# A change to a kernel

A Trainium2 kernel in raw Bass. Each change is traced through the code before it is run; then its result is given, and at the end why.

## The inputs

From the reference program:

~~~python
kernel_name = 'mk_xattn_ffn_d2_seqx_r8_d050d2'
~~~

The reference program's inputs, by name, type and shape:

~~~text
x: float32 [16, 128, 128]
ctx_1024: float32 [16, 128, 128]
fside_BxSx4_0: float32 [16, 128, 4]
L0_xattn_Wq: float32 [1024, 128]
L0_xattn_bq: float32 [1024]
L0_xattn_Wk: float32 [1024, 128]
L0_xattn_bk: float32 [1024]
L0_xattn_Wv: float32 [1024, 128]
L0_xattn_bv: float32 [1024]
L0_xattn_Wo: float32 [128, 1024]
L0_xattn_bo: float32 [128]
L0_xattn_Wg: float32 [16, 8]
L0_xattn_bg: float32 [16]
L0_ffn_w1: float32 [512, 128]
L0_ffn_b1: float32 [512]
L0_ffn_w2: float32 [128, 512]
L0_ffn_b2: float32 [128]
L1_xattn_igate_kernel: float32 [384, 8]
L1_xattn_igate_bias: float32 [8]
L1_xattn_fgate_kernel: float32 [384, 8]
L1_xattn_fgate_bias: float32 [8]
L1_ffn_router_w: float32 [128, 16]
L1_ffn_gate_w: float32 [16, 128, 64]
L1_ffn_up_w: float32 [16, 128, 64]
L1_ffn_down_w: float32 [16, 64, 128]
L1_ffn_shared_gate_w: float32 [128, 128]
L1_ffn_shared_up_w: float32 [128, 128]
L1_ffn_shared_down_w: float32 [128, 128]
~~~

## The kernel

This version passes the check below. Parts that the changes do not touch are left out, as marked.

~~~python
from contextlib import ExitStack
import math
import concourse.bass as bass
from concourse import mybir
F32 = mybir.dt.float32
BF16 = mybir.dt.bfloat16
F16 = mybir.dt.float16
ALU = mybir.AluOpType
ACT = mybir.ActivationFunctionType
AX = mybir.AxisListType
P = 128
B = 16
H0 = 16
DK = 64
HD = H0 * DK
CH = HD // P
HG = 4
UN = H0 // HG
NG = 4
SIDES = 2
# ... lines 21 to 43 left out
W_UP = 64.0
G_UP = 4096.0
EXP_LN = "natural_log_exp_and_others"
NSPLIT = 3
def after(eng, sem, value):
    if isinstance(value, int) and value <= 0:
        return
    eng.wait_ge(sem, value)
class Order:
    def __init__(self, sem):
        self.eng, self.sem, self.n = None, sem, 0
# ... lines 55 to 76 left out
def build(nc, T, out, stage):
    ctx = ExitStack()
    with ctx:
        def sb(name, shape, dt=F32, where=ctx):
            return where.enter_context(nc.sbuf_tensor(name, shape, dt))
        x_sb = sb("x_sb", [P, B, P])
# ... lines 83 to 98 left out
        later = dict(
# ... lines 100 to 120 left out
            q_ready=ctx.enter_context(nc.semaphore("ffn_q_ready")),
# ... lines 122 to 149 left out
        else:
            s_out = ctx.enter_context(nc.semaphore("s_out"))
            with nc.Block() as block:
                @block.sync
                def _(sp):
                    sp.dma_start(out.rearrange("b s d -> s b d"), x_sb[:]).then_inc(s_out, 16)
                    sp.wait_ge(s_out, 16)
def attention_phases(nc, T, sb, scope, x_sb, ctx_sb, ctxT2, ident, identb, bnst, mv, rstd, later, steps):
    places = sb("places", [P, B + 1, P + 2 * NG], F32, scope)
# ... lines 159 to 165 stand in the diff
        biasT=sb("biasT", [P, 3 * CH], F32, scope),
        bo_row=sb("bo_row", [P, P], F32, scope),
        beta=places[:, :, 0:P],
        alpha=places[:, :, P:P + NG],
        gamma=places[:, :, P + NG:],
        least2=sb("least2", [P, 1], F32, scope),
        arg=sb("arg", [P, 2, NG, P], F32, scope),
# ... lines 173 to 175 left out
        emb2=sb("emb2", [P, 2, 2, NG, P], F16, scope),
        vx2=sb("vx2", [P, 2, 2, H0, DK + 1], F16, scope),
    )
    with ExitStack() as prep:
        prepare_phase(nc, T, sb, prep, x_sb, ctx_sb, ctxT2, ident, identb, bnst, mv, rstd, steps, **buf)
# ... lines 181 to 192 stand in the diff
    area = sb("area", [P, B, 2], F32, scope)
    repeat = sb("repeat", [P, NG, P], F32, scope)
    kinds = sb("kinds", [P, B, P], F32, scope)
    kind2 = sb("kind2", [P, 2], F32, scope)
# ... lines 197 to 231 left out
    psT = scope.enter_context(nc.psum_tensor("psT", [P, 3, 4, P], F32))
# ... lines 233 to 235 left out
        sem(n) for n in ("x_in", "ctx_in", "wo_in", "box_in", "wgh_in", "bias_in"))
# ... lines 237 to 239 left out
        sem(n) for n in ("lnshift_ready", "xn_dve", "xn_act", "xn_pool"))
    boxes_ready, repeat_ready, kinds_ready, beta_psum, beta_ready, picked_psum, picked_read, sizes_ready = (
        sem(n) for n in ("boxes_ready", "repeat_ready", "kinds_ready", "beta_psum", "beta_ready", "picked_psum", "picked_read", "sizes_ready"))
    tr_psum, hi_ready, lo_ready, wo_ready = sem("tr_psum"), sem("hi_ready"), sem("lo_ready"), sem("wo_ready")
    dist_ready, square_ready, clip_ready, log_ready, frac_ready, wave_ready, emb_hi, bias_psum, biasT_ready, bo_psum = (
        sem(n) for n in ("dist_ready", "square_ready", "clip_ready", "log_ready", "frac_ready", "wave_ready",
                         "emb_hi", "bias_psum", "biasT_ready", "bo_psum"))
    phase_ready, sizes_psum, angle_ready, rounds_ready, spin_ready, spin_floor, spin_hi_ready, spin2_ready = (
        sem(n) for n in ("phase_ready", "sizes_psum", "angle_ready", "rounds_ready", "spin_ready", "spin_floor",
                         "spin_hi_ready", "spin2_ready"))
    wider_ready, wider_psum, mix_read, mix2_ready, mixer_ready, spun_psum, spun_hi_ready, spun_ready, wgp_ready = (
        sem(n) for n in ("wider_ready", "wider_psum", "mix_read", "mix2_ready", "mixer_ready", "spun_psum",
                         "spun_hi_ready", "spun_ready", "wgp_ready"))
    XN_ACT, XN_POOL = 1, 1
    XN_DVE = 4 - XN_ACT - XN_POOL
# ... lines 255 to 260 stand in the diff
        return wT2[:, k, 0, 4 * half:4 * half + 4], wT2[:, k, 1, 4 * half:4 * half + 4], W_UP
    def flat(a):
        return a.rearrange("p g m -> p (g m)")
    picks = psA[:, 0:2].rearrange("p a (x t) -> p (a x) t", t=2)
# ... lines 265 to 273 left out
    with nc.Block() as block:
        @block.sync
        def _(sp):
            sp.dma_start(box[:], T["fside_BxSx4_0"].rearrange("b s c -> s b c")).then_inc(box_in, 16)
            sp.dma_start(x_sb[:], T["x"].rearrange("b s d -> s b d")).then_inc(x_in, 16)
# ... lines 279 to 283 left out
        def _(act):
# ... lines 285 to 289 left out
            nc.scalar.copy(half_of_kinds(0), columns_of_places()).then_inc(kinds_ready, 1)
            def beta_out(t):
                act.wait_ge(beta_psum, t + 1)
                nc.scalar.copy(beta[:, 4 * t:4 * t + 4], psB[:, t]).then_inc(beta_ready, 1)
            beta_out(0)
            act.wait_ge(sizes_psum, 1)
            nc.scalar.activation(angle[:], sizes_bank, ACT.Ln).then_inc(angle_ready, 1)
# ... lines 297 to 304 left out
            def evacuate(n):
                act.wait_ge(tr_psum, n + 1)
                hi, _, up = halves(n)
                nc.scalar.activation(hi, psT[:, n % 3], ACT.Copy, scale=up).then_inc(hi_ready, 1)
            def evacuate_wo(n):
                act.wait_ge(tr_psum, n + 1)
                nc.scalar.activation(woT[:, 4 * n - 56:4 * n - 52], psT[:, n % 3], ACT.Copy,
                                     scale=1.0 / W_UP).then_inc(wo_ready, 1)
# ... lines 313 to 324 left out
            nc.scalar.activation(arg[:], arg[:], ACT.Square).then_inc(square_ready, 1)
            evacuate(3)
            act.wait_ge(clip_ready, 1)
            nc.scalar.activation(arg[:], arg[:], ACT.Ln).then_inc(log_ready, 1)
            act.wait_ge(log_ready, 1)
            nc.scalar.activation(turns[:], arg[:], ACT.Copy, scale=CYCLES).then_inc(log_ready, 1)
            nc.scalar.preload_act_table(ACT.Sin)
            act.wait_ge(lnshift_ready, 1)
            for t in range(4):
                b = 4 * t + 3
                nc.scalar.activation(xn[:, b], x_sb[:, b], ACT.Identity, bias=lnshift[:, b:b + 1],
                                     scale=rstd[:, b:b + 1]).then_inc(xn_act, 1)
            evacuate(4)
            act.wait_ge(rounds_ready, 1)
            nc.scalar.activation(angle[:], rounds[:], ACT.Sin, scale=-TURN).then_inc(spin_ready, 1)
            evacuate(5)
            act.wait_ge(frac_ready, 1)
# ... lines 342 to 354 stand in the diff
        def _(pool):
            g = nc.gpsimd
            order = steps["pool"].on(pool)
            order.add(g.memset(ident[:], 0.0))
# ... lines 359 to 382 left out
            for t in range(4):
                b = 4 * t + 2
                g.tensor_scalar(xn[:, b], x_sb[:, b], mv[:, b, 0:1], rstd[:, b:b + 1],
                                ALU.subtract, ALU.mult).then_inc(xn_pool, 1)
# ... lines 387 to 399 left out
        def _(dve):
# ... lines 401 to 406 left out
            for z in range(SIDES):
                half = slice(z * P // SIDES, (z + 1) * P // SIDES)
# ... lines 409 to 495 left out
            def low_half(n):
                dve.wait_ge(hi_ready, n + 1)
                hi, lo, up = halves(n)
                v.scalar_tensor_tensor(out=lo, in0=psT[:, n % 3], scalar=up, in1=hi, op0=ALU.mult,
                                       op1=ALU.subtract).then_inc(lo_ready, 1)
# ... lines 501 to 508 left out
            v.scalar_tensor_tensor(out=flat(mix2[:]), in0=flat(mix_hi[:]), scalar=less_mix[:, 0:1],
                                   in1=flat(mix[:, 0]), op0=ALU.mult, op1=ALU.add).then_inc(mix2_ready, 1)
# ... lines 511 to 514 left out
            dve.wait_ge(square_ready, 1)
            v.tensor_scalar(arg[:], arg[:], least2[:, 0:1], None, ALU.max).then_inc(clip_ready, 1)
            dve.wait_ge(angle_ready, 2)
            order.then(v.tensor_scalar(rounds[:], turned[:], ROUND, None, ALU.add))
            v.scalar_tensor_tensor(out=rounds[:], in0=rounds[:], scalar=ROUND, in1=turned[:], op0=ALU.subtract,
                                   op1=ALU.subtract).then_inc(rounds_ready, 1)
# ... lines 521 to 525 left out
            v.scalar_tensor_tensor(out=flat(whole[:].rearrange("p b g m -> p (b g) m")),
                                   in0=flat(whole[:].rearrange("p b g m -> p (b g) m")), scalar=ROUND,
                                   in1=flat(turns[:].rearrange("p b g m -> p (b g) m")), op0=ALU.subtract,
                                   op1=ALU.subtract).then_inc(frac_ready, 1)
            for t in range(4):
                for b in range(4 * t, 4 * t + XN_DVE):
                    v.tensor_scalar(xn[:, b], x_sb[:, b], mv[:, b, 0:1], rstd[:, b:b + 1],
                                    ALU.subtract, ALU.mult).then_inc(xn_dve, 1)
            low_half(4)
            dve.wait_ge(spin_ready, 1)
            v.tensor_scalar(angle[:], angle[:], floor[:, 0:1], None, ALU.max).then_inc(spin_floor, 1)
            low_half(5)
            dve.wait_ge(spin_hi_ready, 1)
            v.scalar_tensor_tensor(out=spin2[:], in0=spin_hi[:], scalar=less_spin[:, 0:1], in1=angle[:],
# ... lines 540 to 546 stand in the diff
                    dve.wait_ge(bo_psum, 1)
                    order.add(v.tensor_tensor(bo_row[:], psA[:, 3], bo_in[:], ALU.add))
                dve.wait_ge(spun_hi_ready, c + 1)
                v.scalar_tensor_tensor(out=spun[:, :, 2 * c:2 * c + 2].rearrange("p j h n -> p j (h n)"),
# ... lines 551 to 554 left out
        def _(pe):
# ... lines 556 to 605 left out
            nc.tensor.transpose(psA[:, 3, 0:3 * CH], biases[:], ident[0:3 * CH, 0:3 * CH]).then_inc(bias_psum, 1)
# ... lines 607 to 636 left out
            for c in range(CH):
                mm = nc.tensor.matmul(psA[:, 3], biasT[:, 2 * CH + c:2 * CH + c + 1].to_broadcast([P, P]), woT[:, c],
                                      start=(c == 0), stop=(c == CH - 1))
            mm.then_inc(bo_psum, 1)
# ... lines 641 to 647 stand in the diff
    qT = sb("qT", [P, 2, CH, P], F32, scope)
    kT = sb("kT", [P, 2, CH, P], F32, scope)
    negmax = sb("negmax", [P, UN, HG], BF16, scope)
    prob = sb("prob", [P, 2, PAIR, P], F32, scope)
    gprob = sb("gprob", [P, 2, PAIR, P], F32, scope)
    gprob2 = sb("gprob2", [P, 2, 2, PAIR, P], F16, scope)
    rsum = sb("rsum", [P, 2, HG], F32, scope)
# ... lines 655 to 668 stand in the diff
    qp_psum, q_ready, kp_psum, k_ready, vp_psum, vhi_ready, v_ready = (
        sem(n) for n in ("qp_psum", "q_ready", "kp_psum", "k_ready", "vp_psum", "vhi_ready", "v_ready"))
# ... lines 671 to 678 stand in the diff
                         "geo_frac_ready"))
    wave_ready, emb_hi = sem("geo_wave_ready"), sem("geo_emb_hi")
    max_ready = sem("max_ready")
# ... lines 682 to 685 left out
    def heads(u):
        first = 2 * HG * (u // 2) + u % 2
# ... lines 688 to 692 left out
    def made(b):
        return not (isinstance(b, int) and b >= B)
    def flat(a):
        return a.rearrange("p g m -> p (g m)")
    def pair_flat(a):
        return a.rearrange("p b g m -> p (b g m)")
    with nc.Block() as block:
# ... lines 700 to 716 left out
        def _(pool):
            nc.clear_and_free_semaphores(steps["spent"])
            def gated():
                pool.sem_inc(pool_gate, 1)
            def low_emb(g, par):
                pool.wait_ge(emb_hi, g)
                gated()
                nc.gpsimd.tensor_tensor(emb2[:, par, 1], wave[:, par], emb2[:, par, 0],
                                        ALU.subtract).then_inc(emb_lo_odd if par else emb_lo_even, 2)
            def low_gprob(b, u):
                pool.wait_ge(gphi_ready, UN * b + u + 1)
                gated()
                pair, z = divmod(u, SIDES)
                nc.gpsimd.tensor_tensor(side(gprob2[:, pair, 1], z), side(gprob[:, pair], z),
                                        side(gprob2[:, pair, 0], z), ALU.subtract).then_inc(gplo_ready, 1)
# ... lines 732 to 735 left out
            def distance(g, par):
                after(pool, turns_ready, g - 3)
                after(pool, whole_ready, g - 3)
                after(pool, dist_ready, g - 2)
                gated()
                nc.gpsimd.tensor_copy(place_now[:], places[:, g]).then_inc(place_ready, 1)
                pool.wait_ge(place_ready, g - 1)
                gated()
                for n in range(NG):
                    ins = nc.gpsimd.tensor_scalar(arg[:, par, n], place_now[:, 0:P], place_now[:, P + n:P + n + 1],
                                                  place_now[:, P + NG + n:P + NG + n + 1], ALU.add, ALU.mult)
                ins.then_inc(dist_ready, 1)
            def square(g, par):
# ... lines 749 to 754 stand in the diff
                gated()
                nc.gpsimd.tensor_scalar(turns[:, par], arg[:, par], CYCLES, 0.0, ALU.mult,
                                        ALU.add).then_inc(turns_ready, 1)
            def spin_of(g, par):
                after(pool, geo_psum, UN * (g - 1))
                gated()
# ... lines 761 to 789 stand in the diff
            over_batches(nc.gpsimd, slots)
        @block.tensor
        def _(pe):
            mm_ = nc.tensor.matmul
            def upper(a):
                return a.bitcast(BF16).rearrange("p (n two) -> p n two", two=2)[:, :, 1]
            def rows_of(h):
                return slice(DK * (h % 2), DK * (h % 2) + DK)
# ... lines 798 to 805 left out
            def q_proj(b, half, into):
                transposed_proj(0, xT2, b, half, into, qp_psum)
            def k_proj(b, half, into):
                transposed_proj(1, ctxT2, b, half, into, kp_psum)
            def v_proj(b, half, into):
                for n, (x_part, w_part) in enumerate(((0, 0), (0, 1), (1, 0))):
                    mm = mm_(into[:], ctxT2[:, x_part, b], wT2[:, 2, w_part, 4 * half:4 * half + 4],
                             start=(n == 0), stop=(n == 2))
                mm.then_inc(vp_psum, 1)
            def maxima(par, pair):
                into = psM[pair]
# ... lines 817 to 829 left out
            def less_maxima(b, pair):
                for odd in range(2):
                    pe.wait_ge(negmax_ready, UN * b + 2 * pair + odd + 1)
                    for j in range(HG):
                        mm = mm_(psS[odd][:, j], negmax[:, 2 * pair + odd, j:j + 1].to_broadcast([P, P]), identb[:],
                                 start=False, stop=(j == HG - 1), skip_group_check=True)
                    mm.then_inc(score_psum, 1)
# ... lines 837 to 852 left out
            def pv(par, u):
                v = psV[:].rearrange("p a m -> p (a m)")
                for j, h in enumerate(heads(u)):
                    for p_part, v_part in ((0, 0), (0, 1), (1, 0)):
                        mm = mm_(v[:, j * (DK + 1):(j + 1) * (DK + 1)], gprob2[:, u // 2, p_part, HG * (u % 2) + j],
                                 vx2[:, par, v_part, h], start=(j == 0 and p_part + v_part == 0),
                                 stop=(j == HG - 1 and p_part == 1), skip_group_check=True)
                mm.then_inc(pv_psum, 1)
            def att_turn(par, half, into):
                for j in range(4):
                    c = 4 * half + j
                    mm = nc.tensor.transpose(into[:, j], att[:, par, 2 * c:2 * c + 2], ident[:])
# ... lines 865 to 871 stand in the diff
            def wait_pv(b, u):
                pe.wait_ge(v_ready, 2 * b + u // 2 + 1)
                pe.wait_ge(gplo_ready, UN * b + 2 * (u // 2) + 2)
                after(pe, att_ready, UN * b + u)
            q_proj(0, 0, aux[2])
            k_proj(0, 0, aux[0])
            q_proj(0, 1, first_q1)
            k_proj(0, 1, first_k1)
            pe.wait_ge(q_ready, 1)
            pe.wait_ge(k_ready, 1)
            maxima(0, 0)
# ... lines 883 to 966 stand in the diff
            def q_out(b, par, half, frm):
                act.wait_ge(qp_psum, 2 * b + half + 1)
                for j in range(4):
                    c = 4 * half + j
                    ins = nc.scalar.activation(qT[:, par, c], frm[:, j], ACT.Identity, bias=biasT[:, c:c + 1])
                ins.then_inc(q_ready, 1)
            def v_hi(b, par, half):
# ... lines 974 to 985 stand in the diff
                after(act, pv_psum, UN * (b - 1) + 2 * pair + 2)
                nc.scalar.copy(side(gprob2[:, pair, 0], z), side(gprob[:, pair], z)).then_inc(gphi_ready, 1)
            def logs(g, par):
                act.wait_ge(clip_ready, g - 1)
                nc.scalar.activation(arg[:, par], arg[:, par], ACT.Ln).then_inc(log_ready, 1)
            def waves(g, par):
                act.wait_ge(frac_ready, g - 1)
                after(act, emb_lo_odd if par else emb_lo_even, g - 1 if par else g - 2)
                nc.scalar.activation(wave[:, par], whole[:, par], ACT.Sin, scale=-TURN).then_inc(wave_ready, 1)
            def high_emb(g, par):
                after(act, wave_ready, g - 1)
                after(act, geo_psum, UN * (g - 1))
                nc.scalar.copy(emb2[:, par, 0], wave[:, par]).then_inc(emb_hi, 1)
            q_out(0, 0, 0, aux[2])
            q_out(0, 0, 1, first_q1)
            def exponentials(b, u):
                act.wait_ge(score_psum, UN * b + u + 1)
                after(act, gprob_ready, UN * (b - 1) + 2 * (u // 2) + 2)
                nc.scalar.activation(prob[:, u // 2, HG * (u % 2):HG * (u % 2) + HG], psS[u % 2][:], ACT.Exp,
                                     scale=DK ** -0.5 / W_UP ** 2).then_inc(prob_ready, 1)
            def slots(b, par, quarter):
# ... lines 1007 to 1047 stand in the diff
            attT_out(B - 1, 1, aux[0])
        @block.vector
        def _(dve):
            v = nc.vector
            def neg_max(b, u):
                dve.wait_ge(max_psum, UN * b + u + 1)
                after(dve, score_psum, UN * (b - 1) + u + 1)
                v.tensor_reduce(negmax[:, u], psM[u // 2][u % 2][:], AX.X, ALU.max, negate=True).then_inc(negmax_ready, 1)
            def weigh(b, u):
                pair, z = divmod(u, SIDES)
                dve.wait_ge(prob_ready, UN * b + 2 * pair + 2)
                dve.wait_ge(geo_psum, UN * b + u + 1)
                after(dve, gplo_ready, UN * (b - 1) + u + 1)
                v.scalar_tensor_tensor(out=side(gprob[:, pair], z), in0=psG[z][:], scalar=1e-6 * G_UP,
                                       in1=side(prob[:, pair], z), op0=ALU.max, op1=ALU.mult).then_inc(gprob_ready, 1)
            def normalise(b, par, u):
                dve.wait_ge(pv_psum, UN * b + u + 1)
                got = psV[:].rearrange("p a m -> p (a m)")[:, 0:HG * (DK + 1)].rearrange("p (h e) -> p h e", h=HG)
                v.reciprocal(rsum[:, u % 2], got[:, :, DK]).then_inc(rsum_ready, 1)
                dve.wait_ge(rsum_ready, UN * b + u + 1)
                after(dve, attT_psum, 2 * b - 2)
                v.tensor_tensor(unit(att[:, par], u), got[:, :, 0:DK],
                                rsum[:, u % 2].unsqueeze(2).to_broadcast([P, HG, DK]),
                                ALU.mult).then_inc(att_ready, 1)
            def k_out(b, par, half, frm):
                dve.wait_ge(kp_psum, 2 * b + half + 1)
                bk = biasT[:, CH + 4 * half:CH + 4 * half + 4].unsqueeze(2).to_broadcast([P, 4, P])
                v.tensor_tensor(kT[:, par, 4 * half:4 * half + 4], frm[:], bk, ALU.add).then_inc(k_ready, 1)
# ... lines 1076 to 1094 stand in the diff
                v.tensor_scalar(flat(whole[:, par]), flat(arg[:, par]), CYCLES, ROUND, ALU.mult,
                                ALU.add).then_inc(whole_ready, 1)
            def fraction(g, par):
                dve.wait_ge(whole_ready, g - 1)
                dve.wait_ge(turns_ready, g - 1)
                v.scalar_tensor_tensor(out=flat(whole[:, par]), in0=flat(whole[:, par]), scalar=ROUND,
                                       in1=flat(turns[:, par]), op0=ALU.subtract,
                                       op1=ALU.subtract).then_inc(frac_ready, 1)
            k_out(0, 0, 0, aux[0])
            neg_max(0, 0)
            neg_max(0, 1)
# ... lines 1106 to 1155 stand in the diff
def quantise_weights(nc, dve, order, later, stage):
    v = nc.vector
    w1, w2, ws, wr = later["w1"], later["w2"], later["ws"], later["wr"]
    if stage == 0:
# ... lines 1160 to 1169 left out
    if stage == 2:
# ... lines 1171 to 1174 left out
        for w, q in ((w1, later["q1"]), (w2, later["q2"])):
            v.tensor_scalar(q[:], w[:], 127.0, None, ALU.min).then_inc(later["q_ready"], 1)
# ... lines 1177 to 1187 left out
def layernorm_all(v, steps, count, order, dve, first, bnst, mv, rstd, eps=LN_EPS):
# ... lines 1189 to 1196 left out
def dve_normalises(v, steps, t, xn, x_sb, mv, rstd):
    for b in range(4 * t, 4 * t + 4 - ACT_XN):
        v.tensor_scalar(xn[:, b], x_sb[:, b], mv[:, b, 0:1], rstd[:, b:b + 1],
                        ALU.subtract, ALU.mult).then_inc(steps["dve_xn"], 1)
# ... lines 1201 to 1210 left out
def stack_part(eng, dest, halves, place, part, sem, chunks=range(GH1)):
# ... lines 1212 to 1216 left out
def ffn_phase(nc, T, sb, scope, x_sb, ctx_sb, ctxT2, ident, identb, bnst, mv, rstd, steps, later, ahead):
# ... lines 1218 to 1220 left out
    def sem(name):
        return scope.enter_context(nc.semaphore(name))
    q1, q2, b1, b2, ws, q_ready = (later[k] for k in ("q1", "q2", "b1", "b2", "ws", "q_ready"))
# ... lines 1224 to 1239 left out
    psT = [scope.enter_context(nc.psum_tensor(f"psFT{i}", [P, TG, P], F32)) for i in range(2)]
# ... lines 1241 to 1246 left out
        sem(n) for n in ("ffn_top_ready", "ffn_top_psum", "ffn_inv_ready", "ffn_qT_psum", "ffn_qT_ready",
                         "ffn_back_psum"))
    xT_psum, xf_ready, xq_ready, h_psum, hid_ready, sc1_ready = (
        sem(n) for n in ("ffn_xT_psum", "ffn_xf_ready", "ffn_xq_ready", "ffn_h_psum", "ffn_hid_ready",
                         "ffn_sc1_ready"))
    hr_ready, hq_ready, y_psum, sc2_ready, y_done = (
        sem(n) for n in ("ffn_hr_ready", "ffn_hq_ready", "ffn_y_psum", "ffn_sc2_ready", "ffn_y_done"))
    with nc.Block() as block:
# ... lines 1255 to 1282 left out
        def _(act):
# ... lines 1284 to 1286 left out
            nc.scalar.copy(q1T[:], psW[:, :, 0:P]).then_inc(qT_ready, 1)
            act_normalises(nc, act, steps, 1, xn, x_sb, rstd)
            act.wait_ge(qT_psum, 2)
            nc.scalar.copy(q2T[:], psW[:, :, 0:P]).then_inc(qT_ready, 1)
# ... lines 1291 to 1317 left out
            for raw, hi, _ in expert_halves(later):
                nc.scalar.activation(hi, raw, ACT.Copy, scale=W_UP).then_inc(later["moe_hi"], 1)
            nc.scalar.copy(ahead["v2"][:, 0, :, :, 0:HW1], ctx_sb[:].rearrange("p b (h e) -> p b h e", h=H1))
        @block.vector
        def _(dve):
# ... lines 1323 to 1347 left out
            for t in range(NT):
                dve.wait_ge(xf_ready, t + 1)
                order.then(v.tensor_scalar(xf[:, t % 2], xf[:, t % 2], 255.0, ROUND, ALU.min, ALU.add))
                v.tensor_scalar(xq[:, TG * t:TG * t + TG].rearrange("p b d -> p (b d)"), xf[:, t % 2], ROUND,
                                None, ALU.subtract).then_inc(xq_ready, 1)
# ... lines 1353 to 1365 left out
            def whole(t):
                order.sync()
                dve.wait_ge(hr_ready, sum(BY_ACT[:t + 1]))
                v.tensor_scalar(hq[:, t], hid[:, t], ROUND, 255.0, ALU.subtract, ALU.min).then_inc(hq_ready, 1)
# ... lines 1370 to 1394 left out
        def _(pe):
            mm_ = nc.tensor.matmul
# ... lines 1397 to 1400 left out
            for k, q in enumerate((q1, q2)):
                pe.wait_ge(q_ready, k + 1)
# ... lines 1403 to 1445 left out
def mlstm_phase(nc, T, sb, scope, x_sb, ctx_sb, ctxT2, ident, identb, bnst, mv, rstd, steps, later, ahead):
# ... lines 1447 to 1452 left out
    def sem(name):
        return scope.enter_context(nc.semaphore(name))
# ... lines 1455 to 1479 left out
    square = sb("square", [P, 2, H1, HW1], F32, scope)
# ... lines 1481 to 1489 left out
    with ExitStack() as prep, nc.Block() as block:
        psT = [prep.enter_context(nc.psum_tensor(f"psMT{i}", [P, 4, P], F32)) for i in range(2)]
# ... lines 1492 to 1529 left out
        def _(act):
# ... lines 1531 to 1534 left out
            for t in range(4):
                act.wait_ge(qT_psum, t + 1)
                nc.scalar.copy(qT2[:, 0, 4 * t:4 * t + 4], psT[t % 2][:]).then_inc(qhi_ready, 1)
# ... lines 1538 to 1540 left out
            nc.scalar.activation(soft[:], soft[:], ACT.Exp, scale=-1.0).then_inc(soft_ready, 1)
            act.wait_ge(soft_ready, 1)
            nc.scalar.activation(soft[:], soft[:], ACT.Ln, bias=1.0).then_inc(soft_ready, 1)
# ... lines 1544 to 1552 left out
        def _(dve):
# ... lines 1554 to 1558 left out
            v.scalar_tensor_tensor(out=gk2[:, 1], in0=flat_gk, scalar=W_UP, in1=gk2[:, 0], op0=ALU.mult,
                                   op1=ALU.subtract).then_inc(gk_ready, 1)
# ... lines 1561 to 1567 left out
            for t in range(4):
                dve.wait_ge(qhi_ready, t + 1)
                v.tensor_tensor(qT2[:, 1, 4 * t:4 * t + 4], psT[t % 2][:], qT2[:, 0, 4 * t:4 * t + 4],
                                ALU.subtract).then_inc(qlo_ready, 1)
# ... lines 1572 to 1585 left out
            v.tensor_tensor(gain[:], psF[:, 0], csum[:], ALU.subtract).then_inc(gain_ready, 1)
# ... lines 1587 to 1596 left out
        def _(pe):
            mm_ = nc.tensor.matmul
# ... lines 1599 to 1626 left out
    with ExitStack() as loop, nc.Block() as block:
# ... lines 1628 to 1635 left out
        def flat(a):
            return a.rearrange("p j n -> p (j n)")
        @block.gpsimd
        def _(pool):
# ... lines 1640 to 1642 left out
            for b in range(B):
                for g in range(G):
                    pool.wait_ge(chi_ready, G * b + g + 1)
                    nc.gpsimd.tensor_tensor(cmat2[:, b % 3, 1, g], cmat[:, b % 2, g], cmat2[:, b % 3, 0, g],
                                            ALU.subtract).then_inc(clo_ready, 1)
            for t in range(4):
                bs = slice(4 * t, 4 * t + 4)
                pool.wait_ge(y_ready, t + 1)
                nc.gpsimd.tensor_tensor(x_sb[:, bs], x_sb[:, bs], xn[:, bs], ALU.add).then_inc(x_ready, 1)
        @block.tensor
        def _(pe):
            mm_ = nc.tensor.matmul
# ... lines 1655 to 1700 left out
        def _(act):
            def decays(b):
                for g in range(G):
# ... lines 1704 to 1706 left out
                    nc.scalar.activation(decay[:, g], psA[n % RING][:], ACT.Exp).then_inc(d_ready, 1)
            def high(b, g):
                act.wait_ge(c_ready, G * b + g + 1)
                after(act, n_psum, b - 2)
                nc.scalar.copy(cmat2[:, b % 3, 0, g], cmat[:, b % 2, g]).then_inc(chi_ready, 1)
# ... lines 1712 to 1725 left out
        def _(dve):
            v = nc.vector
            def weigh(b, g):
                n = G * b + g
                dve.wait_ge(d_ready, n + 1)
                dve.wait_ge(s_psum, n + 1)
                after(dve, clo_ready, n - 2 * G + 1)
                v.scalar_tensor_tensor(out=flat(cmat[:, b % 2, g]), in0=flat(psS[n % RING][:]), scalar=HW1 ** -0.5,
                                       in1=flat(decay[:, g]), op0=ALU.mult, op1=ALU.mult).then_inc(c_ready, 1)
# ... lines 1735 to 1792 left out
def moe_phase(nc, sb, scope, x_sb, ident, identb, bnst, mv, rstd, steps, later, out):
# ... lines 1794 to 1801 left out
    def sem(name):
        return scope.enter_context(nc.semaphore(name))
# ... lines 1804 to 1807 left out
    xT2 = sb("xTe2", [P, 2, B, P], F16, scope)
# ... lines 1809 to 1828 left out
        sem(n) for n in ("moe_xT_psum", "moe_xhi_ready", "moe_xlo_ready", "moe_r_psum",
                         "moe_shifted", "moe_exp_ready"))
    coef_ready, coef_psum, coefT_ready = sem("moe_coef_ready"), sem("moe_coef_psum"), sem("moe_coefT_ready")
    sh_read, sh_made, sh_hi, sh_lo = (sem(n) for n in ("moe_sh_read", "moe_sh_made", "moe_sh_hi", "moe_sh_lo"))
    gu_psum, g_ready, prod_ready, c_psum, inter_ready, hi_ready, lo_ready, down_done, y_ready, stored = (
        sem(n) for n in ("moe_gu_psum", "moe_g_ready", "moe_prod_ready", "moe_c_psum", "moe_inter_ready",
                         "moe_hi_ready", "moe_lo_ready", "moe_down_done", "moe_y_ready", "moe_stored"))
# ... lines 1836 to 1842 left out
    def flat(a):
        return a.rearrange("p b d -> p (b d)")
    with nc.Block() as block:
# ... lines 1846 to 1994 left out
        def _(pe):
            mm_ = nc.tensor.matmul
# ... lines 1997 to 2103 left out
~~~

## The check

Each version is built for the chip and then run in the instruction-level simulator with its race detector on. The run must end, and the outputs must be finite and agree with the reference within bounds. A version can fail by a data race, a semaphore race, a deadlock, NaN or inf, wrong values, a read of memory that it has not written, or a refusal by the build. The simulator fills memory that was never written with NaN and refuses most reads of bytes that still belong to an earlier tile.

## Change 1, to the kernel above

~~~diff
--- before.py
+++ after.py
@@ -159,7 +159,7 @@
     buf = dict(
         xT2=sb("xT2", [P, 2, B, P], F16, scope),
         wT2=sb("wT2", [P, 3, 2, CH, P], F16, scope),
-        woT=sb("woT", [P, CH, P], F32, scope),
+        woT2=sb("woT2", [P, 2, CH, P], F16, scope),
         kron2=sb("kron2", [P, 2, H0, GN], F16, scope),
         spin=sb("spin", [P, B, P], F16, scope),
         spun=sb("spun", [P, QUARTERS, H0, P // SIDES], F16, scope),
@@ -181,12 +181,13 @@
     with ExitStack() as loop:
         attention_loop(nc, T, sb, loop, x_sb, ctxT2, identb, ident, bnst, mv, later, steps, places, **buf)
 def prepare_phase(nc, T, sb, scope, x_sb, ctx_sb, ctxT2, ident, identb, bnst, mv, rstd, steps,
-                  xT2, wT2, woT, kron2, spin, spun, biasT, bo_row, beta, alpha, gamma, least2,
+                  xT2, wT2, woT2, kron2, spin, spun, biasT, bo_row, beta, alpha, gamma, least2,
                   arg, turns, whole, wave, emb2, vx2):
     def sem(name):
         steps["spent"].append(nc.alloc_semaphore(name=name))
         return steps["spent"][-1]
     raw = sb("raw", [P, 4, CH, P], F32, scope)
+    woT = sb("woT", [P, CH, P], F32, scope)
     xn = sb("xn", [P, B, P], F32, scope)
     box = sb("box", [P, B, 4], F32, scope)
     place = sb("place", [P, B, 4], F32, scope)
@@ -255,6 +256,8 @@
     def halves(n):
         if n < 4:
             return ctxT2[:, 0, 4 * n:4 * n + 4], ctxT2[:, 1, 4 * n:4 * n + 4], 1.0
+        if n >= 14:
+            return woT2[:, 0, 4 * n - 56:4 * n - 52], woT2[:, 1, 4 * n - 56:4 * n - 52], W_UP
         if 8 <= n < 12:
             return xT2[:, 0, 4 * n - 32:4 * n - 28], xT2[:, 1, 4 * n - 32:4 * n - 28], 1.0
         k, half = divmod(n - 4, 2) if n < 8 else (2, n - 12)
@@ -342,13 +345,14 @@
             nc.scalar.activation(wave[:], whole[:], ACT.Sin, scale=-TURN).then_inc(wave_ready, 1)
             act.wait_ge(spin_floor, 1)
             nc.scalar.copy(spin_hi[:], angle[:]).then_inc(spin_hi_ready, 1)
-            nc.scalar.preload_act_table(ACT.Exp)
+            nc.scalar.preload_act_table_set(EXP_LN)
             act.wait_ge(wave_ready, 1)
             nc.scalar.copy(emb2[:, 0, 0], wave[:, 0]).then_inc(emb_hi, 1)
             for n in range(6, 14):
                 evacuate(n)
-            evacuate_wo(14)
-            evacuate_wo(15)
+            for n in (14, 15):
+                evacuate_wo(n)
+                evacuate(n)
             for c in range(CH):
                 spun_high(c)
         @block.gpsimd
@@ -540,7 +544,7 @@
                                    op0=ALU.mult, op1=ALU.add).then_inc(spin2_ready, 1)
             dve.wait_ge(bias_psum, 1)
             v.tensor_scalar(biasT[:], psA[:, 3, 0:3 * CH], W_UP, None, ALU.mult).then_inc(biasT_ready, 1)
-            for n in range(6, 14):
+            for n in range(6, 16):
                 low_half(n)
             for c in range(CH):
                 if c == 4:
@@ -641,7 +645,7 @@
             for c in range(4, CH):
                 spun_product(c)
 def attention_loop(nc, T, sb, scope, x_sb, ctxT2, identb, ident, bnst, mv, later, steps, places,
-                   xT2, wT2, woT, kron2, spin, spun, biasT, bo_row, beta, alpha, gamma, least2,
+                   xT2, wT2, woT2, kron2, spin, spun, biasT, bo_row, beta, alpha, gamma, least2,
                    arg, turns, whole, wave, emb2, vx2):
     def sem(name):
         return scope.enter_context(nc.semaphore(name))
@@ -655,14 +659,15 @@
     att = sb("att", [P, 2, H0, DK], F32, scope)
     spin_now = sb("spin_now", [P, 2, P], F16, scope)
     place_now = sb("place_now", [P, P + 2 * NG], F32, scope)
-    attT = sb("attT", [P, CH, P], F32, scope)
+    attT2 = sb("attT2", [P, 2, CH, P], F16, scope)
     def bank(name):
         return scope.enter_context(nc.psum_tensor(name, [P, HG, P], F32))
     psV = bank("psV")
     psG = [scope.enter_context(nc.psum_tensor(f"psG{z}", [P, PAIR, P // SIDES], F32)) for z in range(SIDES)]
     psS = [bank("psS0"), bank("psS1")]
     aux = [bank("aux0"), bank("aux1"), bank("aux2")]
-    psM = [[aux[0], aux[1]], [aux[2], aux[1]]]
+    psM = [[aux[2], aux[1]], [aux[0], aux[1]]]
+    psP = [aux[2], aux[1]]
     first_q1, first_k1 = (psG[z][:].rearrange("p a m -> p (a m)").rearrange("p (j m) -> p j m", m=P) for z in range(SIDES))
     psO = aux[0][:, 0]
     pool_gate = sem("pool_gate")
@@ -671,8 +676,8 @@
     max_psum, negmax_ready, score_psum, prob_ready, geo_psum, gprob_ready, gphi_ready, gplo_ready = (
         sem(n) for n in ("max_psum", "negmax_ready", "score_psum", "prob_ready", "geo_psum", "gprob_ready",
                          "gphi_ready", "gplo_ready"))
-    pv_psum, rsum_ready, att_ready, attT_psum, attT_ready, op_psum, x1_ready, stat_ready = (
-        sem(n) for n in ("pv_psum", "rsum_ready", "att_ready", "attT_psum", "attT_ready", "op_psum",
+    pv_psum, rsum_ready, att_ready, attT_psum, attT_hi, attT_lo, op_psum, x1_ready, stat_ready = (
+        sem(n) for n in ("pv_psum", "rsum_ready", "att_ready", "attT_psum", "attT_hi", "attT_lo", "op_psum",
                          "x1_ready", "stat_ready"))
     dist_ready, square_ready, clip_ready, log_ready, turns_ready, whole_ready, frac_ready = (
         sem(n) for n in ("geo_dist_ready", "geo_square_ready", "geo_clip_ready", "geo_log_ready", "geo_turns_ready", "geo_whole_ready",
@@ -749,6 +754,11 @@
                 pool.wait_ge(dist_ready, g - 1)
                 gated()
                 nc.gpsimd.tensor_tensor(arg[:, par], arg[:, par], arg[:, par], ALU.mult).then_inc(square_ready, 1)
+            def clip(g, par):
+                pool.wait_ge(square_ready, g - 1)
+                gated()
+                nc.gpsimd.tensor_scalar(flat(arg[:, par]), flat(arg[:, par]), least2[:, 0:1], 0.0, ALU.max,
+                                        ALU.add).then_inc(clip_ready, 1)
             def log_cycles(g, par):
                 pool.wait_ge(log_ready, g - 1)
                 after(pool, frac_ready, g - 3)
@@ -761,29 +771,34 @@
                 nc.gpsimd.tensor_copy(spin_now[:, par], spin[:, g]).then_inc(spin_ready, 1)
             spin_of(0, 0)
             def slots(b, par, quarter):
-                if par == 0 and made(b + 2):
+                even, odd = par == 0 and made(b + 2), par == 1 and made(b + 1)
+                if even:
                     if known(b, 0):
                         distance(b + 2, 0)
+                    square(b + 2, 0)
+                if par == 0:
+                    low_emb(b + 1, 1)
+                if even:
                     distance(b + 3, 1)
-                    square(b + 2, 0)
-                elif par == 1 and made(b + 1):
+                if odd:
                     log_cycles(b + 1, 0)
-                    if made(b + 3):
-                        distance(b + 3, 0)
-                if par == 0 and made(b + 2):
-                    square(b + 3, 1)
                 low_gprob(b, 0)
+                if odd and made(b + 3):
+                    distance(b + 3, 0)
                 low_gprob(b, 1)
                 if not known(b, B - 1):
                     spin_of(b + 1, 1 - par)
-                if par == 0:
-                    low_emb(b + 1, 1)
-                elif made(b + 1):
+                if odd:
                     log_cycles(b + 2, 1)
+                if even:
+                    square(b + 3, 1)
+                    clip(b + 2, 0)
+                if odd:
+                    low_emb(b + 1, 0)
+                if even:
+                    clip(b + 3, 1)
                 low_gprob(b, 2)
                 low_gprob(b, 3)
-                if par == 1 and made(b + 1):
-                    low_emb(b + 1, 0)
                 if known(b, 0):
                     for t in range(4):
                         add_bias(t)
@@ -865,7 +880,9 @@
                 mm.then_inc(attT_psum, 1)
             def out_part(into, chunks):
                 for c in chunks:
-                    mm = mm_(into, attT[:, c], woT[:, c], start=(c == 0), stop=(c == CH - 1))
+                    for a_part, w_part in ((0, 0), (0, 1), (1, 0)):
+                        mm = mm_(into, attT2[:, a_part, c], woT2[:, w_part, c], start=(c == 0 and a_part + w_part == 0),
+                                 stop=(c == CH - 1 and a_part == 1))
                 return mm
             def out_proj():
                 out_part(psO, range(CH)).then_inc(op_psum, 1)
@@ -883,84 +900,79 @@
             def slots(b, par, quarter):
                 first, last = known(b, 0), known(b, B - 1)
                 nxt = 1 - par
+                pe.wait_ge(q_ready, 2 * b + 2)
+                if first:
+                    pe.wait_ge(negmax_ready, 1)
+                v_proj(b, 0, psP[0])
                 after(pe, prob_ready, UN * b)
                 scores(par, 0)
-                pe.wait_ge(q_ready, 2 * b + 2)
                 pe.wait_ge(k_ready, 2 * b + 2)
                 if first:
                     pe.wait_ge(negmax_ready, 2)
+                after(pe, x1_ready, b - 1)
                 maxima(par, 1)
-                less_maxima(b, 0)
-                if not last:
-                    after(pe, x1_ready, b - 1)
-                    k_proj(b + 1, 0, aux[0])
-                if not first:
-                    wait_pv(b - 1, 2)
-                    pv(nxt, 2)
-                if not last:
-                    pe.wait_ge(negmax_ready, UN * b + 3)
-                    q_proj(b + 1, 0, aux[2])
                 after(pe, emb_lo_odd if par else emb_lo_even, b + 1 if par else b)
                 after(pe, gprob_ready, UN * b)
                 pe.wait_ge(spin_ready, b + 1)
                 geometry(b, par, quarter, 0)
+                less_maxima(b, 0)
+                if not last:
+                    pe.wait_ge(negmax_ready, UN * b + 3)
+                    k_proj(b + 1, 0, aux[0])
+                pe.wait_ge(negmax_ready, UN * b + 4)
+                v_proj(b, 1, psP[1])
+                if not last:
+                    pe.wait_ge(v_ready, 2 * b + 1)
+                    q_proj(b + 1, 0, aux[2])
+                if not first:
+                    wait_pv(b - 1, 2)
+                    pv(nxt, 2)
+                    if not last:
+                        pe.wait_ge(k_ready, 2 * (b + 1) + 1)
+                    att_turn(nxt, 0, aux[0])
                 pe.wait_ge(prob_ready, UN * b + 2)
                 scores(par, 1)
-                if not last:
-                    pe.wait_ge(k_ready, 2 * (b + 1) + 1)
-                else:
-                    pe.wait_ge(x1_ready, b - 1)
-                v_proj(b, 0, aux[0])
                 if not first:
                     wait_pv(b - 1, 3)
                     pv(nxt, 3)
-                    pe.wait_ge(negmax_ready, UN * b + 4)
-                    att_turn(nxt, 0, aux[1])
+                less_maxima(b, 1)
                 if not last:
                     pe.wait_ge(q_ready, 2 * (b + 1) + 1)
-                else:
-                    pe.wait_ge(negmax_ready, UN * b + 3)
-                v_proj(b, 1, aux[2])
-                less_maxima(b, 1)
-                if not last:
-                    pe.wait_ge(v_ready, 2 * b + 1)
-                    after(pe, attT_ready, 2 * b - 1)
+                    pe.wait_ge(k_ready, 2 * (b + 1) + 1)
+                    pe.wait_ge(v_ready, 2 * b + 2)
                     maxima(nxt, 0)
                 pe.wait_ge(gprob_ready, UN * b + 2)
                 geometry(b, par, quarter, 1)
+                if not first:
+                    pe.wait_ge(att_ready, UN * b)
+                    pe.wait_ge(attT_lo, 2 * b - 1)
+                    att_turn(nxt, 1, aux[0])
+                if not last:
+                    pe.wait_ge(negmax_ready, UN * (b + 1) + 1)
+                    q_proj(b + 1, 1, aux[2])
+                    pe.wait_ge(negmax_ready, UN * (b + 1) + 2)
+                    k_proj(b + 1, 1, aux[1])
                 wait_pv(b, 0)
                 pv(par, 0)
-                if not last:
-                    pe.wait_ge(v_ready, 2 * b + 2)
-                    q_proj(b + 1, 1, aux[2])
                 if not first:
-                    pe.wait_ge(att_ready, UN * b)
-                    if not last:
-                        pe.wait_ge(negmax_ready, UN * (b + 1) + 1)
-                    else:
-                        pe.wait_ge(v_ready, 2 * b + 1)
-                    att_turn(nxt, 1, aux[0])
-                if not last:
-                    pe.wait_ge(negmax_ready, UN * (b + 1) + 2)
-                    k_proj(b + 1, 1, aux[1])
+                    pe.wait_ge(attT_lo, 2 * b)
+                    out_proj()
                 wait_pv(b, 1)
                 pv(par, 1)
-                if not first:
-                    pe.wait_ge(attT_ready, 2 * b)
-                    out_proj()
             over_batches(nc.tensor, slots)
             pe.wait_ge(att_ready, UN * (B - 1) + 2)
+            pe.wait_ge(v_ready, 2 * B)
             att_turn((B - 1) % 2, 0, aux[1])
             wait_pv(B - 1, 2)
             pv((B - 1) % 2, 2)
-            pe.wait_ge(attT_ready, 2 * B - 1)
+            pe.wait_ge(attT_lo, 2 * B - 1)
             out_part(aux[2][:, 0], range(0, CH // 2))
             wait_pv(B - 1, 3)
             pv((B - 1) % 2, 3)
             pe.wait_ge(att_ready, UN * B)
             pe.wait_ge(x1_ready, B - 1)
             att_turn((B - 1) % 2, 1, aux[0])
-            pe.wait_ge(attT_ready, 2 * B)
+            pe.wait_ge(attT_lo, 2 * B)
             out_part(aux[2][:, 0], range(CH // 2, CH)).then_inc(op_psum, 1)
         @block.scalar
         def _(act):
@@ -974,12 +986,12 @@
                 act.wait_ge(vp_psum, 2 * b + half + 1)
                 after(act, pv_psum, UN * (b - 1))
                 nc.scalar.copy(vx2[:, par, 0, 8 * half:8 * half + 8, 0:DK],
-                               aux[2 * half][:].rearrange("p a m -> p (a m)").rearrange("p (h e) -> p h e", e=DK)
+                               psP[half][:].rearrange("p a m -> p (a m)").rearrange("p (h e) -> p h e", e=DK)
                                ).then_inc(vhi_ready, 1)
             def attT_out(b, half, frm):
                 act.wait_ge(attT_psum, 2 * b + half + 1)
                 after(act, op_psum, b)
-                nc.scalar.copy(attT[:, 4 * half:4 * half + 4], frm[:]).then_inc(attT_ready, 1)
+                nc.scalar.copy(attT2[:, 0, 4 * half:4 * half + 4], frm[:]).then_inc(attT_hi, 1)
             def gprob_hi(b, u):
                 pair, z = divmod(u, SIDES)
                 act.wait_ge(gprob_ready, UN * b + u + 1)
@@ -1007,41 +1019,38 @@
                 first, last = known(b, 0), known(b, B - 1)
                 logs_here = par == 0 and made(b + 2)
                 waves_here = par == 1 and made(b + 1)
+                v_hi(b, par, 0)
                 exponentials(b, 0)
+                if par == 0:
+                    high_emb(b + 1, 1)
                 exponentials(b, 1)
+                v_hi(b, par, 1)
+                gprob_hi(b, 0)
                 if not last:
                     q_out(b + 1, 1 - par, 0, aux[2])
-                gprob_hi(b, 0)
-                v_hi(b, par, 0)
+                if not first:
+                    attT_out(b - 1, 0, aux[0])
+                exponentials(b, 2)
                 gprob_hi(b, 1)
-                if not first:
-                    attT_out(b - 1, 0, aux[1])
-                v_hi(b, par, 1)
-                exponentials(b, 2)
                 exponentials(b, 3)
-                if logs_here:
-                    nc.scalar.preload_act_table(ACT.Ln)
-                if par == 0:
-                    high_emb(b + 1, 1)
-                if waves_here:
-                    nc.scalar.preload_act_table(ACT.Sin)
                 if not first:
                     attT_out(b - 1, 1, aux[0])
                 if waves_here:
+                    nc.scalar.preload_act_table(ACT.Sin)
                     waves(b + 1, 0)
-                if logs_here:
-                    logs(b + 2, 0)
-                gprob_hi(b, 2)
-                gprob_hi(b, 3)
                 if not last:
                     q_out(b + 1, 1 - par, 1, aux[2])
                 if logs_here:
-                    logs(b + 3, 1)
-                    nc.scalar.preload_act_table(ACT.Exp)
+                    logs(b + 2, 0)
                 if waves_here:
                     high_emb(b + 1, 0)
+                gprob_hi(b, 2)
+                if waves_here:
                     waves(b + 2, 1)
-                    nc.scalar.preload_act_table(ACT.Exp)
+                    nc.scalar.preload_act_table_set(EXP_LN)
+                if logs_here:
+                    logs(b + 3, 1)
+                gprob_hi(b, 3)
             over_batches(nc.scalar, slots)
             nc.scalar.preload_act_table(ACT.Sqrt)
             attT_out(B - 1, 0, aux[1])
@@ -1076,19 +1085,20 @@
             def v_lo(b, par, half):
                 dve.wait_ge(vhi_ready, 2 * b + half + 1)
                 v.tensor_tensor(vx2[:, par, 1, 8 * half:8 * half + 8, 0:DK],
-                                aux[2 * half][:].rearrange("p a m -> p (a m)").rearrange("p (h e) -> p h e", e=DK),
+                                psP[half][:].rearrange("p a m -> p (a m)").rearrange("p (h e) -> p h e", e=DK),
                                 vx2[:, par, 0, 8 * half:8 * half + 8, 0:DK], ALU.subtract).then_inc(v_ready, 1)
+            def attT_low(b, half, frm):
+                dve.wait_ge(attT_hi, 2 * b + half + 1)
+                v.tensor_tensor(attT2[:, 1, 4 * half:4 * half + 4], frm[:], attT2[:, 0, 4 * half:4 * half + 4],
+                                ALU.subtract).then_inc(attT_lo, 1)
             def residual(b, frm=psO):
                 dve.wait_ge(op_psum, b + 1)
                 dve.wait_ge(x_biased, 4)
-                v.tensor_tensor(x_sb[:, b], x_sb[:, b], frm, ALU.add).then_inc(x1_ready, 1)
+                v.scalar_tensor_tensor(out=x_sb[:, b], in0=frm, scalar=W_UP ** -2, in1=x_sb[:, b], op0=ALU.mult,
+                                       op1=ALU.add).then_inc(x1_ready, 1)
                 dve.wait_ge(x1_ready, b + 1)
                 v.bn_stats(bnst[:, b], x_sb[:, b]).then_inc(stat_ready, 1)
                 v.tensor_reduce(later["rowmax"][:, b], x_sb[:, b], AX.X, ALU.max).then_inc(max_ready, 1)
-            def clip(g, par):
-                dve.wait_ge(square_ready, g - 1)
-                v.tensor_scalar(flat(arg[:, par]), flat(arg[:, par]), least2[:, 0:1], None,
-                                ALU.max).then_inc(clip_ready, 1)
             def whole_cycles(g, par):
                 dve.wait_ge(log_ready, g - 1)
                 after(dve, wave_ready, g - 3)
@@ -1106,50 +1116,51 @@
             k_out(0, 0, 1, first_k1)
             def slots(b, par, quarter):
                 first, last = known(b, 0), known(b, B - 1)
-                clips_here = par == 0 and made(b + 2)
                 turns_here = par == 1 and made(b + 1)
-                neg_max(b, 2)
                 if turns_here:
                     whole_cycles(b + 1, 0)
+                neg_max(b, 2)
                 neg_max(b, 3)
-                if not first:
-                    normalise(b - 1, 1 - par, 2)
+                v_lo(b, par, 0)
                 if not last:
                     k_out(b + 1, 1 - par, 0, aux[0])
                 weigh(b, 0)
-                weigh(b, 1)
-                if clips_here:
-                    clip(b + 2, 0)
                 if turns_here:
                     fraction(b + 1, 0)
-                    whole_cycles(b + 2, 1)
-                v_lo(b, par, 0)
+                if not first:
+                    normalise(b - 1, 1 - par, 2)
+                v_lo(b, par, 1)
+                weigh(b, 1)
                 if not first:
                     normalise(b - 1, 1 - par, 3)
-                v_lo(b, par, 1)
+                    attT_low(b - 1, 0, aux[0])
                 if not last:
                     neg_max(b + 1, 0)
                     neg_max(b + 1, 1)
+                if turns_here:
+                    whole_cycles(b + 2, 1)
+                if not first:
+                    attT_low(b - 1, 1, aux[0])
+                weigh(b, 2)
                 normalise(b, par, 0)
-                weigh(b, 2)
-                weigh(b, 3)
+                if not last:
+                    k_out(b + 1, 1 - par, 1, aux[1])
                 if turns_here:
                     fraction(b + 2, 1)
-                if not last:
-                    k_out(b + 1, 1 - par, 1, aux[1])
-                if clips_here:
-                    clip(b + 3, 1)
                 if known(b, B - 2):
                     quantise_weights(nc, dve, steps["dve"].on(dve), later, 0)
                 if not first:
                     residual(b - 1)
+                weigh(b, 3)
                 normalise(b, par, 1)
                 if known(b, B - 2):
                     quantise_weights(nc, dve, steps["dve"].on(dve), later, 1)
                     quantise_weights(nc, dve, steps["dve"].on(dve), later, 2)
             over_batches(nc.vector, slots)
+            attT_low(B - 1, 0, aux[1])
             for u in (2, 3):
                 normalise(B - 1, (B - 1) % 2, u)
+            attT_low(B - 1, 1, aux[0])
             dve.wait_ge(stat_ready, B - 1)
             aggregate(v, steps["dve"].on(dve), mv, bnst, range(B - 1))
             residual(B - 1, aux[2][:, 0])
~~~

### Trace

1. Hunks in order.
- 159: `woT` (4096 B) becomes `woT2` in `buf`, 2·8·128·2 = 4096 B.
- 181: `woT` moves to the prepare scope; the signature changes.
- 255: `halves(n>=14)` names `woT2`.
- 342: table set; ACT runs `evacuate_wo(n)` then `evacuate(n)`, for 14 and 15.
- 540: `low_half` up to 15.
- 641–655: signature; `attT2`; `psM` swapped, `psP=[aux2,aux1]`.
- 671: `attT_ready` becomes `attT_hi`, `attT_lo`.
- 749–761: Pool gains `clip`; its slots are reordered.
- 865: three-part out product.
- 883: PE slots reordered.
- 974–1007: ACT reads `psP`, writes `attT2`; reordered.
- 1076–1106: DVE gains `attT_low`, scaled `residual`; loses `clip`; reordered.

2. Prepare. Does `low_half(14)` match the right increment? ACT increments `hi_ready` once per `evacuate`, in n order 0..15, so `dve.wait_ge(hi_ready, n + 1)` with 15 is `evacuate(14)`. Both ACT reads of bank 14%3=2 precede that increment; while DVE reads bank 2, ACT reads bank 0. At n=15 the roles are bank 0 against no later ACT read of it. ACT does not wait on DVE here. The PE's bank-reuse waits are left out; transposes 14 and 15 are the last into `psT` by numbering. Closed.

3. Scaling. `v` carries W_UP through `wT2`, `woT2` carries W_UP, and `residual` multiplies by `W_UP ** -2`. The bias row still uses `woT` (1/W_UP) with `biasT` (W_UP). Hi/lo halves drop only lo·lo. Scales agree.

4. Space. The loop scope swaps 4096 for 4096 bytes. The prepare scope grows by 4096 bytes; its total cannot be formed. PSUM in the loop is psV, two psG, two psS, three aux: 8 banks.

5. aux2 on PE, slot b. `v_proj(b,0,aux2)` follows `q_ready 2b+2`, the read of `q_proj(b,1,aux2)`. At b=0 q half 1 was in psG, and maxima(0,0) was in aux2; `negmax_ready 1` covers it. `q_proj(b+1,0)` waits `v_ready 2b+1`; `maxima(nxt,0)` waits `q_ready 2b+3`; `q_proj(b+1,1)` waits `negmax_ready 4b+5`. Every reuse has its reader waited on.

6. aux1. `maxima(par,1)` waits `k_ready 2b+2` (b=0: `negmax_ready 2`); `v_proj(b,1)` waits `negmax_ready 4b+4`; `maxima(nxt,0)` waits `v_ready 2b+2`; `k_proj(b+1,1)` waits `negmax_ready 4b+6`. Closed.

7. aux0, the busiest. `maxima(par,1)` waits `x1_ready b-1`, i.e. residual(b-2). `k_proj(b+1,0)` waits `negmax_ready 4b+3`. `att_turn(nxt,0)` waits `k_ready 2b+3`. `att_turn(nxt,1)` waits `attT_lo 2b-1`, and that DVE read follows ACT's through `attT_hi 2b-1`. `out_proj` waits `attT_lo 2b`. At b=15 `att_turn(14,0)` has `negmax_ready 64` in place of the skipped k wait. ACT and DVE never read one `att_turn` half in the bank at once, since `attT_low` waits `attT_hi`; the Trainium skill says that two engines in one bank and quadrant collide, reads included. Closed.

8. `attT2` reuse. `attT_out(b-1,·)` waits `op_psum b-1`, so the product for b-2 is over; `attT_low` inherits this through `attT_hi`. Counts: slot 1 gives lo 1 and 2, matching 2b-1 and 2b.

9. Does slot b deadlock? Middle trip b=3 (odd).
- DVE opens with `whole_cycles(4,0)`: `log_ready` 3, from ACT slot 2. Then neg_max 2 and 3, freeing PE up to v_proj(3,1); ACT's first item v_hi(3,0) lets `v_lo` give `v_ready` 7.
- PE geometry and less_maxima(3,0) need only slot-2 work (`spin_ready` 4, `emb_lo_odd` 4) and neg_max(3,0),(3,1), which DVE issued in slot 2. ACT exp 0, 1 follow; weigh(3,0) gets `prob_ready` 14.
- `fraction(4,0)` needs `turns_ready` 3: Pool's first item in the slot. `normalise(2,2)` needs pv(2,2), which PE issues before waiting `prob_ready` 14. v_lo(3,1) and weigh(3,1) follow; `normalise(2,3)` needs pv(2,3) which waits `att_ready` 11, just produced.
- ACT gprob_hi(3,0), q_out(4,0), attT_out(2,0) feed `attT_low`; exp 2, 3 use less_maxima(3,1), before any PE wait on `attT_lo`.
- maxima(4,0) needs v_ready 8, q_ready 9, k_ready 9, all above. att_turn(2,1), then ACT attT_out(2,1), then `attT_low(2,1)`, then weigh(3,2).
- pv(3,0) needs `gplo_ready` 14: Pool low_gprob(3,1), after `distance(6,0)` whose `whole_ready` 3 came first on DVE. normalise(3,0), k_out(4,1), fraction(5,1) follow; the last needs `log_cycles(5,1)`, which Pool issues before low_emb.
- ACT `waves(5,1)` then gprob_hi(3,3); no earlier DVE item needs the latter. No cycle.

10. Even slot, b=2. ACT `logs(4,0)` sits ahead of gprob_hi(2,2); it needs Pool clip(4,0), which follows low_gprob(2,1) and square(5,1). low_gprob(2,1) uses gprob_hi(2,1), earlier on ACT. clip(5,1) precedes low_gprob(2,2) without needing ACT. `low_emb(3,1)` early on Pool needs `high_emb(3,1)`, which ACT issues after exp(2,0), and that needs no Pool work of this slot. Closed.

11. Pool `clip` as a new operation: does the cube of in-place steps stay ordered? `square_ready` g-1 is waited on by the same queue; ACT waits `clip_ready`. Operands are SBUF with one pointer scalar, a form already near `tensor_scalar(xn...)` on Pool. `distance(g)` overwrites `arg` only after `turns_ready` and `whole_ready` g-3, the two readers of g-2. Closed.

12. emb and wave counts: `waves(2,0)` gives 1, `waves(3,1)` gives 2. high_emb(g) wants g-1 and `geo_psum 4(g-1)`, all geometry of g-2. low_emb adds 2 per parity: waves(4,0) wants 2, geometry(3) wants odd 4. They agree. At b=14 and 15 the `made` guards drop the same items on all engines; low_emb(15,1) and high_emb(15,1) both survive.

13. Activation tables. Even slots run Exp and Ln with no switch; the Trainium skill says the set named by `EXP_LN` holds both. Odd slots load Sin after the last exp and return to `EXP_LN` after the second wave. Prepare ends on `EXP_LN`.

14. Tail. `v_ready 32` frees aux1 and aux2; `attT_lo 31` precedes the first half product into aux2. `normalise(15,2)` comes after attT_low(15,0) while PE has already issued pv(15,2). `att_turn(15,1,aux0)` waits `x1_ready 15`, residual(14) in slot 15. `attT_lo 32` precedes the last part. The group's start is only at chunk 0 part (0,0). Closed.

15. No fault was found. The riskiest access is the repeated use of aux0 by `att_turn(nxt,1)`, closed by `pe.wait_ge(attT_lo, 2 * b - 1)`. What remains open is the unseen prepare space total. The forecast is a pass.

Verdict before the run: it passes the check (chance of passing: 85 in 100).

### Result

The version passed the check.

## Why change 1 passed

A near version failed with a data race:

~~~text
PsumBankConflict: PSUM bank conflict (core 0): DVE READ(psT) and the earlier Activation READ(psT) both use PSUM bank 2, partitions 0-31, and nothing orders them: the earlier instruction is Activation instruction #38 and engine DVE is only synchronized with Activation instructions through #37.
Prior Instruction I-136 : ACT Activation wait:S[tr_psum]>=15 out=[dt.float32@woT_set:[[1024, 128], [1, 512]]] in=[dt.float32@psT_set+1024:[[1536, 128], [1, 512]], 0, 0.015625, 0] func=ActivationFunctionType.Copy  update:S[wo_ready]++1
[cut]
~~~

From that version to this one:

~~~diff
--- before.py
+++ after.py
@@ -352,6 +352,6 @@
                 evacuate(n)
             for n in (14, 15):
+                evacuate_wo(n)
                 evacuate(n)
-                evacuate_wo(n)
             for c in range(CH):
                 spun_high(c)
~~~

The new place most easily broken is `psT`, which two engines now read for n = 14 and 15: ACT twice (`evacuate_wo(n)` into `woT`, `evacuate(n)` into `woT2`) and DVE once in `low_half(n)`. `low_half` waits only on `hi_ready`, which `evacuate` increments; nothing in `low_half` waits on `wo_ready`. The order `evacuate_wo(n)` then `evacuate(n)` keeps it right: the signalling read is ACT's last of that bank. For n = 14, `dve.wait_ge(hi_ready, n + 1)` asks for 15 and so covers both ACT reads of bank 14 % 3 = 2.

The near version swaps the two calls. `hi_ready` reaches 15 while the `evacuate_wo(14)` read is still to come. The message names that read: `wait:S[tr_psum]>=15`, input `psT_set+1024` (element 2·512, bank 2), scale 0.015625 = 1/64, update `wo_ready`. It is Activation instruction #38, and DVE is synchronized only through #37.

The rule is in the PSUM page and the message: two engines must not use one bank and quadrant at once, read against read included. The TensorE page's strict FIFO for ACT makes the later increment cover the earlier read.

In the loop, `attT_low` has the same shape: one ACT read, then DVE behind `attT_hi`.

On a chip. No chip run of this version is shown, and a pass in the simulator leaves that open.

The trace in hindsight. The forecast was right. Step 2 decided it: "Both ACT reads of bank 14%3=2 precede that increment", exactly the order the near version breaks. Recounted: 14 % 3 = 2 and 15 % 3 = 0; `attT2` is 2·8·128·2 = 4096 bytes; in slot 3 `prob_ready` 14, `att_ready` 11 and `gplo_ready` 14 are as written. Step 15 ranked the `aux0` reuse as riskiest; the near run shows that the `psT` order matters as well, while an `aux0` fault was not run. The pass settles the open prepare space total. Step 2 left PE's `psT` reuse waits unseen, and step 15 left that total uncounted; both rested on left-out lines.

To carry over. When a change adds a second read of a PSUM bank on the engine that signals another reader, check that the increment the other engine waits on belongs to the last of those reads or to a later compute instruction of that engine; unordered reads by two engines in one bank and quadrant conflict too.
